# Convolutional token encoder, three attentions, ternary feed-forward and routed experts

A Trainium2 kernel in raw Bass, and a series of changes to it. Each change is traced through the code, then its result is given.

The kernel gives the tensor, vector, scalar, pool and sync engines one instruction queue each, and named semaphores order them. The tensor queue writes its products and transposes into the eight banks of `ps`, and the vector and scalar engines move the results to SBUF. Convolutions make the tokens, then three attention layers over five tokens follow, with a quantised feed-forward after the first, and then a routed expert stage. Inside the vector queue, `step` counts instructions on `dve_steps`, and `settle` waits until that count, less an optional number of the newest steps, has been reached. The tensor queue waits for counts such as `weighted`, `hq` and `zq` before it reads what the other engines wrote.

## The inputs

The reference program's inputs, by name, type and shape:

~~~text
x: float32 [64, 1, 750]
L0_tok_w1: float32 [32, 1, 15]
L0_tok_b1: float32 [32]
L0_tok_w2: float32 [64, 32, 7]
L0_tok_b2: float32 [64]
L0_tok_w3: float32 [256, 64, 9]
L0_tok_b3: float32 [256]
L0_tok_w4: float32 [256, 8, 3]
L0_tok_b4: float32 [256]
L0_tok_w5: float32 [256, 256, 1]
L0_tok_b5: float32 [256]
L0_tok_rope_freqs: float32 [8]
L0_tok_norm_w: float32 [256]
L0_attn_w_qkv: float32 [768, 256]
L0_attn_b_qkv: float32 [768]
L0_attn_w_o: float32 [256, 256]
L0_attn_b_o: float32 [256]
L0_ffn_w1: float32 [1024, 256]
L0_ffn_conv_w: float32 [1024, 1, 3]
L0_ffn_conv_b: float32 [1024]
L0_ffn_w2: float32 [256, 1024]
L1_attn_Wq: float32 [256, 256]
L1_attn_bq: float32 [256]
L1_attn_Wk: float32 [256, 256]
L1_attn_bk: float32 [256]
L1_attn_Wv: float32 [256, 256]
L1_attn_bv: float32 [256]
L1_attn_Wo: float32 [256, 256]
L1_attn_bo: float32 [256]
L1_ffn_ln1_g: float32 [256]
L1_ffn_ln1_b: float32 [256]
L1_ffn_ln2_g: float32 [256]
L1_ffn_ln2_b: float32 [256]
L1_ffn_wq: float32 [256, 256]
L1_ffn_bq: float32 [256]
L1_ffn_wk: float32 [256, 256]
L1_ffn_bk: float32 [256]
L1_ffn_wv: float32 [256, 256]
L1_ffn_bv: float32 [256]
L1_ffn_wo: float32 [256, 256]
L1_ffn_bo: float32 [256]
L1_ffn_gate_w: float32 [256, 8]
L1_ffn_gate_b: float32 [8]
L1_ffn_w1: float32 [8, 256, 1024]
L1_ffn_b1: float32 [8, 1024]
L1_ffn_w2: float32 [8, 1024, 256]
L1_ffn_b2: float32 [8, 256]
~~~

## The kernel

This version passes the check below. Parts that the changes do not touch are left out, as marked.

~~~python
from contextlib import ExitStack
import numpy as np
import concourse.bass as bass
from concourse import mybir
F32 = mybir.dt.float32
BF16 = mybir.dt.bfloat16
F32R = mybir.dt.float32r
I32 = mybir.dt.int32
ALU = mybir.AluOpType
ACT = mybir.ActivationFunctionType
AX = mybir.AxisListType
P = 128
B, L = 64, 750
T = 5
D = 256
KC = D // P
NT = 4
BT = B // NT
R = BT * T
N = B * T
C1, K1, S1 = 32, 15, 8
C2, K2, S2 = 64, 7, 4
K3, S3 = 9, 5
TM = P // C1
NG, NJ = 8, 3
WIN = NJ * TM * S1
L1, L2 = 94, 24
HA = 8
HB = 16
DB = D // HB
FF = 1024
FG = FF // P
E = 8
CAP = 128
ROUNDS = -(-N // CAP)
RING = 3
PRELOADS = 8
ROUND = 12582912.0
PI = float(np.pi)
TURN = [6.28125]
TURN.append(float((np.float32(2 * np.pi - TURN[0]).view(np.uint32) & np.uint32(0xFFFFF000)).view(np.float32)))
TURN.append(float(np.float32(2 * np.pi - TURN[0] - TURN[1])))
COLS = [("b1", 1), ("b2", 1), ("b3", 2), ("b4", 2), ("cw", 24), ("cb", 8),
        ("g1", 2), ("h1", 2), ("g2", 2), ("h2", 2),
        ("eb1", 64)]
ROWS = [("b5", D), ("nw", D), ("bo0", D), ("bo1", D), ("bo2", D),
        ("gb", E), ("fr", 8)]
CONST = [("ident", P), ("tpos", 1), ("rank", E), ("before", R), ("slot", E), ("slots", E * CAP)]
def places(table):
    at, out = 0, {}
    for name, n in table:
        out[name] = (at, n)
        at += n
    return out, at
COL, NCOL = places(COLS)
ROW, NROW = places(ROWS)
CON, NCON = places(CONST)
def tower(nc, a, out):
    with ExitStack() as ctx:
        def sb(name, shape, dt=F32):
            return ctx.enter_context(nc.sbuf_tensor(name, shape, dt))
        sems = {}
        def S(name):
            if name not in sems:
                sems[name] = ctx.enter_context(nc.semaphore(name))
            return sems[name]
        ps = ctx.enter_context(nc.psum_tensor("ps", [P, 8, 512], F32))
# ... lines 68 to 89 left out
        onesb = sb("onesb", [P, P], BF16)
        def col(name, i=0, p=slice(None)):
            at = COL[name][0] + i
            return cols[p, at:at + 1]
        def row(name):
            at, n = ROW[name]
            return rows[:, at:at + n]
        def cst(name, p=slice(None)):
            at, n = CON[name]
            return con[p, at:at + n]
        ident = cst("ident")
        ARENA = max(78 * B, 2 * FG * N)
# ... lines 102 to 111 left out
        X = sb("X", [R, NT, D])
        Y = sb("Y", [R, NT, D])
        Z = sb("Z", [R, NT, D])
        Zq = sb("Zq", [R, NT, D], BF16)
        ZT = sb("ZT", [P, KC, N])
        ZqT = sb("ZqT", [P, KC, N], BF16)
        QKV = sb("QKV", [P, T, 3, P])
        SC = sb("SC", [P, T, T, 8])
        smax = sb("smax", [P, T, 8])
        OT = sb("OT", [P, KC, N])
# ... lines 122 to 163 left out
        FFB = [3, 4, 5, 6, 7, 3, 4, 5]
        block = ctx.enter_context(nc.Block())
        def rounds(eng, work):
            work(0)
            eng.wait_ge(S("most"), 1)
            most_of_one = eng.value_load(mosti[0:1, 0:1], min_val=0, max_val=N)
            for r in range(1, ROUNDS):
                with eng.If(most_of_one > r * CAP):
                    work(r)
        @block.sync
        def _(sp):
            def load(dst, name, sem):
                sp.dma_start(dst, a[name]).then_inc(S(sem), 16)
            load(xw[:], "xw", "ld_x")
            load(w1[:], "w1", "ld_x")
# ... lines 179 to 196 left out
            def experts(r):
                for x in range(r * E, (r + 1) * E):
                    if x >= RING:
                        sp.wait_ge(S("down"), x - RING + 1)
                    sp.dma_start(ring1[:, x % RING], a["e1"][x % E]).then_inc(S(f"ld_e{x % RING}"), 16)
                    sp.dma_start(ring2[:, x % RING], a["e2"][x % E]).then_inc(S(f"ld_e{x % RING}"), 16)
# ... lines 203 to 209 left out
        def _(pool):
            n = [0]
            def step(ins):
                n[0] += 1
                ins.then_inc(S("pool_steps"), 1)
            def settle():
                pool.wait_ge(S("pool_steps"), n[0])
# ... lines 217 to 227 left out
            for w, (src, dst) in enumerate(((f1, f1q), (f2, f2q))):
# ... lines 229 to 232 left out
                settle()
                nc.gpsimd.tensor_scalar(dst[:], src[:], -1.0, None, ALU.max).then_inc(S("w_ternary"), 1)
            def add_bias(name, done, before):
                pool.wait_ge(S(done), before)
                nc.gpsimd.tensor_tensor(X[:], X[:], row(name).unsqueeze(1).to_broadcast([R, NT, D]),
                                        ALU.add).then_inc(S("residual"), 1)
# ... lines 239 to 251 left out
        def _(act):
            def copy_out(dst, src):
                return nc.scalar.activation(dst, src, ACT.Identity)
            loads = [0]
            def preload(func):
                nc.scalar.activation(warm[:, loads[0]:loads[0] + 1], con[0:1, 0:1], func)
                loads[0] += 1
# ... lines 259 to 291 left out
            for h in range(2):
                act.wait_ge(S("conv5_biased"), h + 1)
                nc.scalar.activation(Y[:, 2 * h:2 * h + 2, :], Y[:, 2 * h:2 * h + 2, :],
                                     ACT.Gelu).then_inc(S("h5"), 1)
            preload(ACT.Sqrt)
            for i in range(NT):
                act.wait_ge(S("roped"), i // 2 + 1)
                ins = nc.scalar.activation(junk[:, i], Z[:, i, :], ACT.Square, accum_out=ve[:, 0, i:i + 1])
            ins.then_inc(S("squares"), 1)
            def root(tag, m=1):
                act.wait_ge(S(tag + "_var"), 1)
                nc.scalar.activation(sd[:, 0:m], ve[:, 0:m], ACT.Sqrt, scale=4.0).then_inc(S(tag + "_root"), 1)
            def half_T(tag, affine=None):
                act.wait_ge(S(tag + "_turned"), 1)
                if affine:
                    nc.scalar.activation(ZT[:, 0, :], ps[:, 0, 0:N], ACT.Identity, bias=col(affine[1], 0),
                                         scale=col(affine[0], 0)).then_inc(S(tag + "_T"), 1)
                else:
                    copy_out(ZT[:, 0, :], ps[:, 0, 0:N]).then_inc(S(tag + "_T"), 1)
# ... lines 311 to 313 left out
            def attended(l):
                act.wait_ge(S("mixed"), 2 * l + 1)
                copy_out(OT[:].rearrange("p h (b t) -> p t h b", t=T)[:, 0:4],
                         ps[:, 5, :].rearrange("p (t h b) -> p t h b", t=4, h=2)).then_inc(S("mixed_T"), 1)
# ... lines 318 to 322 left out
            for g in range(FG):
                act.wait_ge(S("hid_scaled"), g + 1)
                nc.scalar.activation(hidc[:, g, :], hid[:, g, :], ACT.Identity, bias=col("cb", g),
                                     scale=cwq[:, 3 * g + 1:3 * g + 2]).then_inc(S("tap1"), 1)
            for g in range(FG):
                act.wait_ge(S("conv_done"), g + 1)
                nc.scalar.activation(hid[:, g, :], hidc[:, g, :], ACT.Silu).then_inc(S("silu"), 1)
            preload(ACT.Sqrt)
            def softmax_attention(l):
                preload(ACT.Exp)
                act.wait_ge(S("less"), l)
                nc.scalar.activation(SC[:], SC[:], ACT.Exp, scale=DB ** -0.5).then_inc(S("exp"), 1)
                preload(ACT.Sqrt)
                attended(l)
# ... lines 337 to 346 left out
            def experts(r):
                def gathered(x):
                    act.wait_ge(S("gathered"), x + 1)
                    if x >= 2:
                        act.wait_ge(S("up"), 2 * (x - 1))
                    for k in range(KC):
                        ins = nc.scalar.activation(xe[:, x % 2, k, :], ps[:, x % 2, k * CAP:(k + 1) * CAP],
                                                   ACT.Identity, bias=col("h2", k), scale=col("g2", k))
                    ins.then_inc(S("xe"), 1)
                gathered(r * E)
                for x in range(r * E, (r + 1) * E):
                    act.wait_ge(S("up"), 2 * x + 1)
                    if x >= 2:
                        act.wait_ge(S("down"), x - 1)
                    for g in range(4):
                        ins = nc.scalar.activation(mid[:, x % 2, g, :], ps[:, 2, g * CAP:(g + 1) * CAP], ACT.Relu,
                                                   bias=col("eb1", x % E * FG + g))
                    ins.then_inc(S("mid_a"), 1)
                    if x + 1 < (r + 1) * E:
                        gathered(x + 1)
            rounds(act, experts)
        @block.vector
        def _(dve):
            n = [0]
            def step(ins):
                n[0] += 1
                ins.then_inc(S("dve_steps"), 1)
            def settle(but=0):
                dve.wait_ge(S("dve_steps"), n[0] - but)
            V_ = nc.vector
            dve.wait_ge(S("ld_con"), 16)
            V_.tensor_copy(beforeb[:], cst("before", slice(0, R)))
            V_.tensor_copy(identb[:], ident).then_inc(S("const_bf"), 1)
            dve.wait_ge(S("ld_rows"), 16)
            for s in range(2):
                step(V_.tensor_scalar(ang[:, s, :], row("fr"), cst("tpos", slice(0, R)), None, ALU.mult))
            settle()
            step(V_.tensor_scalar(trn[:, 0, :], ang[:, 0, :], 1.0 / (2 * PI), 0.25, ALU.mult, ALU.add))
            step(V_.tensor_scalar(trn[:, 1, :], ang[:, 1, :], 1.0 / (2 * PI), None, ALU.mult))
            settle()
            step(V_.tensor_scalar(trn[:], trn[:], ROUND, None, ALU.add))
            settle()
            step(V_.tensor_scalar(trn[:], trn[:], ROUND, None, ALU.subtract))
            settle()
            for c in TURN:
                step(V_.scalar_tensor_tensor(out=ang[:], in0=trn[:], scalar=-c, in1=ang[:],
                                             op0=ALU.mult, op1=ALU.add))
                settle()
            step(V_.tensor_scalar(ang[:, 0, :], ang[:, 0, :], PI / 2, None, ALU.add))
            settle()
            V_.tensor_scalar(ang[:], ang[:], 3.1415925, -3.1415925, ALU.min, ALU.max).then_inc(S("angles"), 1)
            dve.wait_ge(S("ld_f1"), 16)
            V_.tensor_reduce(wsum[:, 0:1], f1[:], AX.X, ALU.add, apply_absolute_value=True)
            dve.wait_ge(S("ld_f2"), 16)
            V_.tensor_reduce(wsum[:, 1:2], f2[:], AX.X, ALU.add, apply_absolute_value=True).then_inc(S("w_sums"), 1)
            dve.wait_ge(S("w_total"), 1)
            step(V_.tensor_scalar(wiv[:], ps[:, 4, 0:2], 1.0 / (FF * D), 1e-5, ALU.mult, ALU.max))
            settle()
            step(V_.reciprocal(wsc[:], wiv[:]))
            settle()
            V_.tensor_scalar(cwq[:], cols[:, COL["cw"][0]:COL["cw"][0] + 24], wiv[:, 0:1], None,
                             ALU.mult).then_inc(S("w_scale"), 2)
            b5 = row("b5").unsqueeze(1).to_broadcast([R, 2, D])
            def b5_add(h):
                dve.wait_ge(S("conv5"), h + 1)
                V_.tensor_tensor(Y[:, 2 * h:2 * h + 2, :], ps[0:R, 2 + h, :].rearrange("p (i d) -> p i d", i=2),
                                 b5, ALU.add).then_inc(S("conv5_biased"), 1)
            dve.wait_ge(S("sincos"), 1)
            cosb = cs[:, 0, :].unsqueeze(1).to_broadcast([R, 2 * HB, 8])
            sinb = cs[:, 1, :].unsqueeze(1).to_broadcast([R, 2 * HB, 8])
            for h in range(2):
                b5_add(h)
                dve.wait_ge(S("h5"), h + 1)
                yv = Y[:, 2 * h:2 * h + 2].rearrange("p i (h k c) -> p (i h) k c", h=HB, c=2)
                zv = Z[:, 2 * h:2 * h + 2].rearrange("p i (h k c) -> p (i h) k c", h=HB, c=2)
# ... lines 422 to 427 left out
                step(V_.tensor_tensor(zv[:, :, :, 0], zv[:, :, :, 0], t0, ALU.subtract))
                V_.tensor_tensor(zv[:, :, :, 1], zv[:, :, :, 1], t1, ALU.add).then_inc(S("roped"), 1)
            def inverse_root(tag, m=1):
                r_, t_, v_, s_ = rs[:, 0:m], rt[:, 0:m], ve[:, 0:m], sd[:, 0:m]
                dve.wait_ge(S(tag + "_root"), 1)
                step(V_.reciprocal(rt[:, 0:m], sd[:, 0:m]))
                settle()
                step(V_.tensor_tensor(t_, t_, v_, ALU.mult))
                settle()
                step(V_.scalar_tensor_tensor(out=t_, in0=s_, scalar=0.25, in1=t_, op0=ALU.mult, op1=ALU.add))
                settle()
                step(V_.reciprocal(r_, t_))
                settle()
            dve.wait_ge(S("squares"), 1)
            V_.tensor_scalar(ve[:, 0], ve[:, 0], 1.0 / D, 1e-8, ALU.mult, ALU.add).then_inc(S("rms_var"), 1)
            inverse_root("rms")
# ... lines 444 to 447 left out
            def stats(tiles):
                for i in tiles:
                    step(V_.bn_stats(st[:, i, :], X[:, i, :]))
            def layernorm(tag, twice=False):
# ... lines 452 to 455 left out
                if twice:
                    step(V_.tensor_scalar(ve[:, 1], mv[:, :, 1], 1e-5, None, ALU.add))
                    settle()
                    V_.scalar_tensor_tensor(out=ve[:, 0], in0=ve[:, 1], scalar=1e-5, in1=mv[:, :, 1],
                                            op0=ALU.mult, op1=ALU.add).then_inc(S(tag + "_var"), 1)
                else:
                    V_.tensor_scalar(ve[:, 0], mv[:, :, 1], 1e-5, None, ALU.add).then_inc(S(tag + "_var"), 1)
                dve.wait_ge(S(tag + "_var"), 1)
                inverse_root(tag, 1 + twice)
                for i in range(NT):
                    V_.tensor_scalar(Z[:, i, :], X[:, i, :], mv[:, i, 0:1], rs[:, 0, i:i + 1],
                                     ALU.subtract, ALU.mult).then_inc(S(tag + "_z"), 1)
            def half_T(tag, affine=None):
                dve.wait_ge(S(tag + "_turned"), 2)
                if affine:
                    V_.tensor_scalar(ZT[:, 1, :], ps[:, 1, 0:N], col(affine[0], 1), col(affine[1], 1),
                                     ALU.mult, ALU.add).then_inc(S(tag + "_T"), 1)
                else:
                    V_.tensor_copy(ZT[:, 1, :], ps[:, 1, 0:N]).then_inc(S(tag + "_T"), 1)
            def add_out(sem, before, banks):
                dve.wait_ge(S("residual"), before // 2 + 1)
                for h in range(2):
                    dve.wait_ge(S(sem), before + h + 1)
                    step(V_.tensor_tensor(X[:, 2 * h:2 * h + 2, :],
                                          ps[0:R, banks + h, :].rearrange("p (i d) -> p i d", i=2),
                                          X[:, 2 * h:2 * h + 2, :], ALU.add))
                    settle()
                    stats((2 * h, 2 * h + 1))
            stats(range(NT))
            layernorm("ln0")
            half_T("ln0")
            def attention(l, heads, bank_out):
                hh = heads // 2
                dh = D // heads
                sc = SC[:, :, :, 0:hh] if hh < 8 else SC[:]
                def sums(i, j):
                    step(V_.tensor_reduce(sc[:, i, j], prod[:, i, j].rearrange("p i j (h d) -> p i j h d", d=dh),
                                          AX.X, ALU.add))
                for t in range(T):
                    now, past, upto = slice(t, t + 1), slice(0, t), slice(0, t + 1)
                    dve.wait_ge(S("qkv"), T * l + t + 1)
                    step(V_.tensor_tensor(QKV[:, t].rearrange("p c f -> p (c f)"), ps[:, t, 0:3 * P], bqkv[:, l, :],
                                          ALU.add))
                    if t:
                        settle(1)
                        sums(slice(t - 1, t), past)
                        if t > 1:
                            sums(slice(0, t - 1), slice(t - 1, t))
                    settle(min(t, 2))
                    step(V_.tensor_tensor(prod[:, t, upto], QKV[:, t, 0:1, :].to_broadcast([P, t + 1, P]),
                                          QKV[:, upto, 1, :], ALU.mult))
                    if t:
                        step(V_.tensor_tensor(prod[:, past, t], QKV[:, past, 0, :],
                                              QKV[:, now, 1, :].to_broadcast([P, t, P]), ALU.mult))
                settle()
                sums(slice(T - 1, T), slice(0, T))
                sums(slice(0, T - 1), slice(T - 1, T))
                settle()
                scv = sc
                if l:
                    step(V_.tensor_reduce(smax[:], scv.rearrange("p i j h -> p i h j"), AX.X, ALU.max))
                    settle()
                    V_.tensor_tensor(scv, scv, smax[:].unsqueeze(2).to_broadcast([P, T, T, hh]),
                                     ALU.subtract).then_inc(S("less"), 1)
                    dve.wait_ge(S("exp"), l)
                    step(V_.tensor_reduce(smax[:], scv.rearrange("p i j h -> p i h j"), AX.X, ALU.add))
                    settle()
                    step(V_.reciprocal(smax[:], smax[:]))
                    settle()
                    step(V_.tensor_tensor(scv, scv, smax[:].unsqueeze(2).to_broadcast([P, T, T, hh]), ALU.mult))
                    settle()
                for i in range(T):
                    V_.tensor_tensor(prod[:, i].rearrange("p j (h d) -> p j h d", h=hh),
                                     QKV[:, :, 2, :].rearrange("p j (h d) -> p j h d", h=hh),
                                     scv[:, i].unsqueeze(3).to_broadcast([P, T, hh, dh]),
                                     ALU.mult).then_inc(S("weighted"), 1)
                dve.wait_ge(S("mixed"), 2 * l + 2)
                V_.tensor_copy(OT[:].rearrange("p h (b t) -> p h b t", t=T)[:, :, :, 4],
                               ps[:, 6, 0:P].rearrange("p (h b) -> p h b", h=2)).then_inc(S("mixed_T"), 1)
                add_out("projected", 2 * l, bank_out)
            dve.wait_ge(S("ld_bqkv"), 32)
            attention(0, HA, 0)
            def act_scale(tag):
                step(V_.tensor_scalar(amax[:], amax[:], 1e-5, None, ALU.max))
                settle()
                step(V_.reciprocal(qs[:], amax[:]))
                step(V_.tensor_scalar(iv[:], amax[:], 1.0 / 127.0, None, ALU.mult))
                settle()
                step(V_.tensor_scalar(qs[:], qs[:], 127.0, None, ALU.mult))
                settle()
            def diagonal(sc, tag):
                V_.tensor_tensor(diag[:], ident[0:R, 0:R].unsqueeze(1).to_broadcast([R, NT, R]),
                                 sc[:].unsqueeze(2).to_broadcast([R, NT, R]), ALU.mult).then_inc(S(tag), 1)
            layernorm("ln1")
            dve.wait_ge(S("ln1_z"), NT)
            step(V_.tensor_reduce(amax[:], Z[:], AX.X, ALU.max, apply_absolute_value=True))
            settle()
            act_scale("zq")
            for i in range(NT):
                step(V_.tensor_scalar(Z[:, i, :], Z[:, i, :], qs[:, i:i + 1], ROUND, ALU.mult, ALU.add))
            settle()
            step(V_.tensor_scalar(Z[:], Z[:], ROUND, 127.0, ALU.subtract, ALU.min))
            settle()
            V_.tensor_scalar(Zq[:], Z[:], -128.0, None, ALU.max).then_inc(S("zq"), 1)
            diagonal(iv, "iv1_diag")
            dve.wait_ge(S("zq_turned"), 2)
# ... lines 562 to 565 left out
            def taps(g):
                return (hid[:, g, :].rearrange("p (b t) -> p b t", t=T),
                        hidc[:, g, :].rearrange("p (b t) -> p b t", t=T))
            for g in range(FG + 2):
                if g < FG:
                    dve.wait_ge(S("ff1"), g + 1)
                    V_.tensor_tensor(hid[:, g, :], ps[:, FFB[g], 0:N], bc[:], ALU.mult).then_inc(S("hid_scaled"), 1)
                if 1 <= g <= FG:
                    src, dst = taps(g - 1)
                    dve.wait_ge(S("tap1"), g)
# ... lines 576 to 578 left out
                if g >= 2:
                    src, dst = taps(g - 2)
                    dve.wait_ge(S("tap0"), g - 1)
                    V_.scalar_tensor_tensor(out=dst[:, :, 0:T - 1], in0=src[:, :, 1:T],
                                            scalar=cwq[:, 3 * g - 4:3 * g - 3], in1=dst[:, :, 0:T - 1],
                                            op0=ALU.mult, op1=ALU.add).then_inc(S("conv_done"), 1)
            for h in range(2):
                dve.wait_ge(S("silu"), FG // 2 * (h + 1))
                step(V_.tensor_reduce(bc[:] if h else mx1[:],
                                      hid[:, FG // 2 * h:FG // 2 * (h + 1)].rearrange("p g n -> p n g"), AX.X,
                                      ALU.max, apply_absolute_value=True))
            settle()
            V_.tensor_tensor(mx1[:], mx1[:], bc[:], ALU.max).then_inc(S("mx1"), 1)
            dve.wait_ge(S("mx1_turned"), 1)
            step(V_.tensor_reduce(amax[:], ps[0:R, 0, :].rearrange("p (i c) -> p i c", i=NT), AX.X, ALU.max))
            settle()
            act_scale("hq")
            diagonal(qs, "qs2_diag")
            step(V_.tensor_scalar(iv[:], iv[:], wiv[0:R, 1:2], None, ALU.mult))
            dve.wait_ge(S("qs2_bc"), 1)
            step(V_.tensor_copy(bc[:], ps[:, 1, 0:N]))
            settle()
            for g in range(FG + 2):
                if g < FG:
                    step(V_.tensor_tensor(hid[:, g, :], hid[:, g, :], bc[:], ALU.mult))
                if 1 <= g <= FG:
                    settle(1)
                    step(V_.tensor_scalar(hid[:, g - 1, :], hid[:, g - 1, :], 127.0, -128.0, ALU.min, ALU.max))
                if g >= 2:
                    settle(min(2, FG + 1 - g))
                    V_.tensor_scalar(hq[:, g - 2, :], hid[:, g - 2, :], ROUND, ROUND,
                                     ALU.add, ALU.subtract).then_inc(S("hq"), 1)
            for i in range(NT):
                dve.wait_ge(S("ff2"), i // 2 + 1)
                step(V_.scalar_tensor_tensor(out=X[:, i, :], in0=ps[0:R, 2 + i // 2, (i % 2) * D:(i % 2 + 1) * D],
                                             scalar=iv[:, i:i + 1], in1=X[:, i, :],
                                             op0=ALU.mult, op1=ALU.add))
                if i % 2:
                    settle()
                    stats((i - 1, i))
            layernorm("ln2")
            half_T("ln2")
            attention(1, HB, 0)
            layernorm("ln3", twice=True)
            half_T("ln3", ("g1", "h1"))
            attention(2, HB, 0)
            dve.sem_inc(S("attended2"), 1)
            layernorm("ln4")
            half_T("ln4", ("g2", "h2"))
            dve.wait_ge(S("logits"), 1)
            step(V_.tensor_tensor(lg[:], ps[0:R, 2, 0:NT * E].rearrange("p (i e) -> p i e", i=NT),
                                  row("gb").unsqueeze(1).to_broadcast([R, NT, E]), ALU.add))
            settle()
            step(V_.tensor_reduce(lm[:], lg[:], AX.X, ALU.max))
            settle()
            step(V_.tensor_tensor(lg[:], lg[:], lm[:].unsqueeze(2).to_broadcast([R, NT, E]), ALU.is_equal))
            settle()
            step(V_.tensor_tensor(lg[:], lg[:], cst("rank", slice(0, R)).unsqueeze(1).to_broadcast([R, NT, E]),
                                  ALU.mult))
            settle()
            step(V_.tensor_reduce(lm[:], lg[:], AX.X, ALU.max))
            settle()
            step(V_.tensor_tensor(ohb[:], lg[:], lm[:].unsqueeze(2).to_broadcast([R, NT, E]), ALU.is_equal))
            V_.tensor_tensor(oh[:], lg[:], lm[:].unsqueeze(2).to_broadcast([R, NT, E]),
                             ALU.is_equal).then_inc(S("onehot"), 1)
            step(V_.tensor_scalar(first[:], lm[:], -float(CAP), float(CAP * E), ALU.mult, ALU.add))
# ... lines 645 to 654 left out
            def experts(r):
# ... lines 656 to 668 left out
                V_.tensor_tensor(diag[:], ident[0:R, 0:R].unsqueeze(1).to_broadcast([R, NT, R]),
                                 key[:].unsqueeze(2).to_broadcast([R, NT, R]), ALU.mult).then_inc(S("key_diag"), 1)
                def chooser(x):
                    if x >= 2:
                        dve.wait_ge(S("gathered"), x - 1)
                    at = CON["slots"][0] + x % E * CAP
                    V_.tensor_tensor(perm[:, x % 2], con[0:R, at:at + CAP].unsqueeze(1).to_broadcast([R, NT, CAP]),
                                     key[:].unsqueeze(2).to_broadcast([R, NT, CAP]),
                                     ALU.is_equal).then_inc(S("perm"), 1)
                def chooser_T(x):
                    if x >= 2:
                        dve.wait_ge(S("scattered"), x - 1)
                    at = CON["slot"][0] + x % E
                    V_.tensor_scalar(permT[:, x % 2, :], keyb[:], con[:, at:at + 1], None,
                                     ALU.is_equal).then_inc(S("permT"), 1)
# ... lines 684 to 712 left out
        def _(pe):
            mm = nc.tensor.matmul
            pe.wait_ge(S("ld_x"), 32)
            for j in range(NJ):
                mm(ps[:, j, :], w1[:, j, :], xw[:], start=True, stop=True).then_inc(S("conv1"), 1)
            pe.wait_ge(S("ld_w2"), 16)
            pe.wait_ge(S("h1"), NJ)
            for q in range(3):
                for s in range(2):
                    ins = mm(ps[:, 3 + q, :], w2[:, s, :], H1[:, 8 * q + s:8 * q + s + 8, :],
                             start=(s == 0), stop=(s == 1))
                ins.then_inc(S("conv2"), 1)
# ... lines 725 to 727 left out
            for m in range(KC):
                for k in range(5):
                    ins = mm(ps[:, 6 + m, 0:N], w3[:, k, m * P:(m + 1) * P], H2[:, 2 * k:2 * k + 21:S3, :],
                             start=(k == 0), stop=(k == 4))
                ins.then_inc(S("conv3"), 1)
            pe.wait_ge(S("ones"), 1)
            pe.wait_ge(S("w_sums"), 1)
            mm(ps[:, 4, 0:2], ones[:], wsum[:], start=True, stop=True).then_inc(S("w_total"), 1)
            pe.wait_ge(S("ld_w4"), 16)
            for m in range(KC):
                pe.wait_ge(S("h3"), m + 1)
                for k in range(3):
                    ins = mm(ps[:, m, 0:N], w4[:, m, k, :], H3[:, m, k:k + T, :], start=(k == 0), stop=(k == 2))
                ins.then_inc(S("conv4"), 1)
            pe.wait_ge(S("ld_w5"), 16)
            pe.wait_ge(S("h4"), 2)
            def token_major(bank, lhs, rhs, sem, nk=KC):
                for i in range(NT):
                    for k in range(nk):
                        ins = mm(ps[0:R, bank + i // 2, (i % 2) * D:(i % 2 + 1) * D],
                                 lhs(k, i), rhs(k), start=(k == 0), stop=(k == nk - 1))
                    if i % 2:
                        ins.then_inc(S(sem), 1)
            def tile(x):
                return lambda k, i: x[:, k, i * R:(i + 1) * R]
            token_major(2, tile(H4), lambda k: w5[:, k, :], "conv5")
            def turn(src, tag, wait):
                pe.wait_ge(S("ld_con"), 16)
                for k in range(KC):
                    for i in range(NT):
                        if k == 0:
                            pe.wait_ge(S(wait), i + 1)
                        ins = nc.tensor.transpose(ps[:, k, i * R:(i + 1) * R], src[:, i, k * P:(k + 1) * P],
                                                  ident[0:R, 0:R])
                    ins.then_inc(S(tag), 1)
            turn(Z, "ln0_turned", "ln0_z")
            def attention(l, ln):
                pe.wait_ge(S(f"ld_a{l}"), 32)
                pe.wait_ge(S(ln + "_T"), 2)
                for t in range(T):
                    for k in range(KC):
                        for h in range(2):
                            ins = mm(ps[64 * h:64 * h + 64, t, 0:3 * P], ZT[:, k, t:N:T], wqkv[l][:, k, h, :],
                                     start=(k == 0), stop=(k == 1))
                    ins.then_inc(S("qkv"), 1)
                for i in range(T):
                    pe.wait_ge(S("weighted"), T * l + i + 1)
                    for j in range(T):
                        ins = mm(ps[:, 5 + i // 4, (i % 4) * P:(i % 4 + 1) * P], prod[:, i, j, :], ident,
                                 start=(j == 0), stop=(j == T - 1))
                    if i >= 3:
                        ins.then_inc(S("mixed"), 1)
                pe.wait_ge(S("mixed_T"), 2 * l + 2)
                token_major(0, tile(OT), lambda k: wo[l][:, k, :], "projected")
            attention(0, "ln0")
            pe.wait_ge(S("const_bf"), 1)
            pe.wait_ge(S("zq"), 1)
            for k in range(KC):
                for i in range(NT):
                    ins = nc.tensor.transpose(ps[:, k, :].bitcast(BF16)[:, i * R:(i + 1) * R],
                                              Zq[:, i, k * P:(k + 1) * P], identb[0:R, 0:R])
                ins.then_inc(S("zq_turned"), 1)
            pe.wait_ge(S("iv1_diag"), 1)
            mm(ps[:, 2, 0:N], ones[0:R, :], diag[:], start=True, stop=True).then_inc(S("iv1_bc"), 1)
            pe.wait_ge(S("zq_T"), 2)
            pe.wait_ge(S("w_ternary"), 2)
            for g in range(FG):
                if g >= 5:
                    pe.wait_ge(S("hid_scaled"), g - 4)
                for k in range(KC):
                    ins = mm(ps[:, FFB[g], 0:N], f1q[:, k * FF + g * P:k * FF + (g + 1) * P], ZqT[:, k, :],
                             start=(k == 0), stop=(k == 1))
                ins.then_inc(S("ff1"), 1)
            pe.wait_ge(S("mx1"), 1)
            for i in range(NT):
                ins = nc.tensor.transpose(ps[0:R, 0, i * P:(i + 1) * P], mx1[:, i * R:(i + 1) * R], ident)
            ins.then_inc(S("mx1_turned"), 1)
            pe.wait_ge(S("qs2_diag"), 1)
            mm(ps[:, 1, 0:N], ones[0:R, :], diag[:], start=True, stop=True).then_inc(S("qs2_bc"), 1)
            for g in range(FG):
                pe.wait_ge(S("hq"), g + 1)
                for i in range(NT):
                    ins = mm(ps[0:R, 2 + i // 2, i % 2 * D:(i % 2 + 1) * D], hq[:, g, i * R:(i + 1) * R],
                             f2q[:, g * D:(g + 1) * D], start=(g == 0 and i % 2 == 0), stop=True,
                             skip_group_check=True)
                    if g == FG - 1 and i % 2:
                        ins.then_inc(S("ff2"), 1)
            turn(Z, "ln2_turned", "ln2_z")
            attention(1, "ln2")
            turn(Z, "ln3_turned", "ln3_z")
            attention(2, "ln3")
            turn(Z, "ln4_turned", "ln4_z")
            pe.wait_ge(S("ld_gw"), 32)
            pe.wait_ge(S("ln4_T"), 2)
            for i in range(NT):
                for k in range(KC):
                    ins = mm(ps[0:R, 2, i * E:(i + 1) * E], ZT[:, k, i * R:(i + 1) * R], gw[:, k, :],
                             start=(k == 0), stop=(k == 1))
            ins.then_inc(S("logits"), 1)
            pe.wait_ge(S("onehot"), 1)
            for i in range(NT):
                ins = nc.tensor.transpose(ps[0:E, 3, i * R:(i + 1) * R], oh[:, i, :], ident[0:R, 0:R])
            ins.then_inc(S("oh_turned"), 1)
            for i in range(NT + 1):
                for j in range(min(i + 1, NT)):
                    ins = mm(ps[0:R, 4, i * E:(i + 1) * E], beforeb[:] if j == i else onesb[0:R, 0:R], ohb[:, j, :],
                             start=(j == 0), stop=(j == min(i, NT - 1)))
            ins.then_inc(S("ranks"), 1)
            def experts(r):
                pe.wait_ge(S("key_diag"), r + 1)
                if r:
                    pe.wait_ge(S("y_parts"), r * E)
                mm(ps[:, 5, 0:N], ones[0:R, :], diag[:], start=True, stop=True).then_inc(S("key_bc"), 1)
                def gather(x):
                    pe.wait_ge(S("perm"), x + 1)
                    if x >= 2:
                        pe.wait_ge(S("xe"), x - 1)
                    for k in range(KC):
                        for part, z in enumerate((zhi, zlo)):
                            for i in range(NT):
                                ins = mm(ps[:, x % 2, k * CAP:(k + 1) * CAP], z[:, i, k * P:(k + 1) * P],
                                         perm[:, x % 2, i, :], start=(part == 0 and i == 0),
                                         stop=(part == 1 and i == NT - 1))
                    ins.then_inc(S("gathered"), 1)
                def up(x):
                    pe.wait_ge(S(f"ld_e{x % RING}"), 32 * (x // RING + 1))
                    pe.wait_ge(S("xe"), x + 1)
                    for g in range(FG):
                        if x >= 1 and g % 4 == 0:
                            pe.wait_ge(S("mid_v" if g else "mid_a"), x)
                        for k in range(KC):
                            ins = mm(ps[:, 2 + g // 4, g % 4 * CAP:(g % 4 + 1) * CAP],
                                     ring1[:, x % RING, k, g * P:(g + 1) * P], xe[:, x % 2, k, :],
                                     start=(k == 0), stop=(k == 1))
                        if g % 4 == 3:
                            ins.then_inc(S("up"), 1)
                def down(x):
                    if x >= 2:
                        pe.wait_ge(S("y_parts"), x - 1)
                    for g in range(FG):
                        if g % 4 == 0:
                            pe.wait_ge(S("mid_v" if g else "mid_a"), x + 1)
                        ins = mm(ps[:, 4 + x % 2, 0:D], mid[:, x % 2, g, :], ring2[:, x % RING, g, :],
                                 start=(g == 0), stop=(g == FG - 1))
                    ins.then_inc(S("down"), 1)
                def scatter(x):
                    pe.wait_ge(S("permT"), x + 1)
                    pe.wait_ge(S("y_parts"), x + 1)
                    for i in range(NT):
                        for part, y in enumerate((yhi, ylo)):
                            ins = mm(ps[0:R, 6 + i // 2, i % 2 * D:(i % 2 + 1) * D],
                                     permT[:, x % 2, i * R:(i + 1) * R], y[:, x % 2, :],
                                     start=(x == 0 and i % 2 == 0 and part == 0), stop=True, skip_group_check=True)
                    ins.then_inc(S("scattered"), 1)
# ... lines 882 to 899 left out
def _turned(w):
    o, i = w.shape
    return np.ascontiguousarray(w.T.reshape(i // P, P, o).transpose(1, 0, 2))
def _halves(v):
    return v.reshape(-1, P).T
def _layout(x):
# ... lines 906 to 950 left out
    c = {
        "b1": np.tile(f["L0_tok_b1"], TM)[:, None], "b2": np.tile(f["L0_tok_b2"], 2)[:, None],
# ... lines 953 to 965 left out
    con = {
# ... lines 967 to 969 left out
        "slots": np.tile(np.arange(E * CAP), (P, 1)) * 1.0,
        "tpos": (p % T)[:, None] * 1.0, "rank": np.tile(E - np.arange(E), (P, 1)) * 1.0,
# ... lines 972 to 974 left out
def kernel(**inputs):
# ... lines 976 to 980 left out
    for name, v in _layout(inputs).items():
        arrays[f"in_{name}"] = v
        aps[name] = nc.dram_tensor(f"in_{name}", v.shape, _mybir.dt.from_np(v.dtype), kind="ExternalInput").ap()
    out = nc.dram_tensor("out", (B, T, D), F32, kind="ExternalOutput").ap()
# ... lines 985 to 988 left out
~~~

## The check

Each version is built for the chip and then run in the instruction-level simulator with its race detector on. The run must end, and the outputs must be finite and agree with the reference within bounds. A version can fail by a data race (a PSUM bank conflict among them), a semaphore race, a deadlock, NaN or inf, wrong values, a read of memory that it has not written, or a refusal by the build. The simulator fills memory that was never written with NaN and refuses most reads of bytes that still belong to an earlier tile.

## Change 1, to the kernel above

This one passes the check and is taken as given; some later changes start from it.

~~~diff
--- before.py
+++ after.py
@@ -34,6 +34,7 @@
 CAP = 128
 ROUNDS = -(-N // CAP)
 RING = 3
+AWAKE = 3
 PRELOADS = 8
 ROUND = 12582912.0
 PI = float(np.pi)
@@ -508,9 +509,11 @@
                         step(V_.tensor_tensor(prod[:, past, t], QKV[:, past, 0, :],
                                               QKV[:, now, 1, :].to_broadcast([P, t, P]), ALU.mult))
                 settle()
+                dve.sem_inc(S("attending"), 1)
                 sums(slice(T - 1, T), slice(0, T))
                 sums(slice(0, T - 1), slice(T - 1, T))
                 settle()
+                dve.sem_inc(S("attending"), 1)
                 scv = sc
                 if l:
                     step(V_.tensor_reduce(smax[:], scv.rearrange("p i j h -> p i h j"), AX.X, ALU.max))
@@ -524,6 +527,7 @@
                     settle()
                     step(V_.tensor_tensor(scv, scv, smax[:].unsqueeze(2).to_broadcast([P, T, T, hh]), ALU.mult))
                     settle()
+                dve.sem_inc(S("attending"), 1)
                 for i in range(T):
                     V_.tensor_tensor(prod[:, i].rearrange("p j (h d) -> p j h d", h=hh),
                                      QKV[:, :, 2, :].rearrange("p j (h d) -> p j h d", h=hh),
@@ -541,8 +545,8 @@
                 step(V_.reciprocal(qs[:], amax[:]))
                 step(V_.tensor_scalar(iv[:], amax[:], 1.0 / 127.0, None, ALU.mult))
                 settle()
-                step(V_.tensor_scalar(qs[:], qs[:], 127.0, None, ALU.mult))
-                settle()
+                V_.tensor_scalar(qs[:], qs[:], 127.0, None, ALU.mult).then_inc(S(tag + "_scale"), 1)
+                dve.wait_ge(S(tag + "_scale"), 1)
             def diagonal(sc, tag):
                 V_.tensor_tensor(diag[:], ident[0:R, 0:R].unsqueeze(1).to_broadcast([R, NT, R]),
                                  sc[:].unsqueeze(2).to_broadcast([R, NT, R]), ALU.mult).then_inc(S(tag), 1)
@@ -748,6 +752,11 @@
                                  lhs(k, i), rhs(k), start=(k == 0), stop=(k == nk - 1))
                     if i % 2:
                         ins.then_inc(S(sem), 1)
+            def awake(sem=None, value=0, products=AWAKE):
+                if sem:
+                    pe.wait_ge(S(sem), value)
+                for _ in range(products):
+                    mm(ps[:, 7, :], onesb[:], onesb[:].unsqueeze(1).to_broadcast([P, 4, P]), start=True, stop=True)
             def tile(x):
                 return lambda k, i: x[:, k, i * R:(i + 1) * R]
             token_major(2, tile(H4), lambda k: w5[:, k, :], "conv5")
@@ -781,6 +790,9 @@
                 token_major(0, tile(OT), lambda k: wo[l][:, k, :], "projected")
             attention(0, "ln0")
             pe.wait_ge(S("const_bf"), 1)
+            awake(products=4)
+            for sem, value in (("ln1_var", 1), ("ln1_root", 1), ("ln1_z", 1), ("ln1_z", NT), ("zq_scale", 1)):
+                awake(sem, value)
             pe.wait_ge(S("zq"), 1)
             for k in range(KC):
                 for i in range(NT):
@@ -798,11 +810,16 @@
                     ins = mm(ps[:, FFB[g], 0:N], f1q[:, k * FF + g * P:k * FF + (g + 1) * P], ZqT[:, k, :],
                              start=(k == 0), stop=(k == 1))
                 ins.then_inc(S("ff1"), 1)
-            pe.wait_ge(S("mx1"), 1)
+            pe.wait_ge(S("hid_scaled"), FG)
+            for g in range(FG):
+                awake("conv_done", g + 1)
+            awake("silu", FG)
+            awake("mx1", 1)
             for i in range(NT):
                 ins = nc.tensor.transpose(ps[0:R, 0, i * P:(i + 1) * P], mx1[:, i * R:(i + 1) * R], ident)
             ins.then_inc(S("mx1_turned"), 1)
-            pe.wait_ge(S("qs2_diag"), 1)
+            awake("mx1_turned", 1)
+            awake("qs2_diag", 1, 0)
             mm(ps[:, 1, 0:N], ones[0:R, :], diag[:], start=True, stop=True).then_inc(S("qs2_bc"), 1)
             for g in range(FG):
                 pe.wait_ge(S("hq"), g + 1)
@@ -812,10 +829,19 @@
                              skip_group_check=True)
                     if g == FG - 1 and i % 2:
                         ins.then_inc(S("ff2"), 1)
+            awake(products=4)
+            awake("ln2_var", 1)
+            awake("ln2_root", 1)
             turn(Z, "ln2_turned", "ln2_z")
             attention(1, "ln2")
+            awake(products=4)
+            awake("ln3_var", 1)
+            awake("ln3_root", 1)
             turn(Z, "ln3_turned", "ln3_z")
             attention(2, "ln3")
+            awake(products=4)
+            awake("ln4_var", 1)
+            awake("ln4_root", 1)
             turn(Z, "ln4_turned", "ln4_z")
             pe.wait_ge(S("ld_gw"), 32)
             pe.wait_ge(S("ln4_T"), 2)
~~~

## Change 2, to the kernel above

~~~diff
--- before.py
+++ after.py
@@ -501,7 +501,8 @@
                         sums(slice(t - 1, t), past)
                         if t > 1:
                             sums(slice(0, t - 1), slice(t - 1, t))
-                    settle(min(t, 2))
+                    else:
+                        settle()
                     step(V_.tensor_tensor(prod[:, t, upto], QKV[:, t, 0:1, :].to_broadcast([P, t + 1, P]),
                                           QKV[:, upto, 1, :], ALU.mult))
                     if t:
~~~

In `attention`, the change keeps a `settle()` between the `QKV[:, t]` add and the products only for `t == 0`, leaving later steps with the `settle(1)` before `sums`. Two things are to be checked: whether `settle(1)` covers the `prod` writes that `sums` reads, and whether the `QKV[:, t]` add is complete before the products read it when `t` is at least 1.

Let s be the count of vector steps before the loop over t. At t = 0 the add is s+1, `settle()` waits for it, and the product that writes slice (0, 0) of `prod` is s+2. At t = 1 the add is s+3, so `settle(1)` waits for s+2. The reduce in `sums`, step s+4, reads slice (0, 0), whose write is counted. In later steps the add is again the newest, so `settle(1)` covers both earlier products. The first place holds.

At t = 1 the next instruction reads `QKV[:, t, 0:1, :]`. The `else` is not taken, so the newest wait is still s+2, while s+3 writes that part of `QKV`. The Trainium skill's page "VectorE: DVE Perf Modes" says that the drain does not make a same-engine read after write safe. It also reports that one intervening op, as `sums` is here, removed the stale reads it measured. The check requires a counted wait or an explicit drain, and neither stands between the two, so the read of `QKV` is a data race.

Verdict: it fails with a data race.

Result: the version failed with a data race.

~~~text
RaceCondition: Single-core race (core 0)
READ(QKV) without proper synchronization with prior op WRITE(QKV) which is DVE instruction #62, but this READ is only synchronized with DVE instructions through #61.
Prior Instruction I-696 : DVE TensorTensor wait:S[qkv]>=2 out=[dt.float32@QKV_set+384:[[1920, 128], [1, 384]]] in=[dt.float32@ps_set+512:[[4096, 128], [1, 384]], dt.float32@bqkv_set:[[1152, 128], [1, 384]]] op=AluOpType.add  update:S[dve_steps]++1
Current Instruction I-699 : DVE TensorTensor out=[dt.float32@arena_set+640:[[5120, 128], [1, 256]]] in=[dt.float32@QKV_set+384:[[1920, 128], [0, 2], [1, 128]], dt.float32@QKV_set+128:[[1920, 128], [384, 2], [1, 128]]] op=AluOpType.mult  update:S[dve_steps]++1
~~~

## Change 3, on top of change 1

This one passes the check and is taken as given; a later change starts from it.

~~~diff
--- before.py
+++ after.py
@@ -769,6 +769,9 @@
                         ins = nc.tensor.transpose(ps[:, k, i * R:(i + 1) * R], src[:, i, k * P:(k + 1) * P],
                                                   ident[0:R, 0:R])
                     ins.then_inc(S(tag), 1)
+            for sem, value in (("h5", 1), ("roped", 1), ("roped", 2), ("squares", 1), ("rms_root", 1),
+                               ("ln0_var", 1), ("ln0_root", 1)):
+                awake(sem, value)
             turn(Z, "ln0_turned", "ln0_z")
             def attention(l, ln):
                 pe.wait_ge(S(f"ld_a{l}"), 32)
@@ -779,6 +782,12 @@
                             ins = mm(ps[64 * h:64 * h + 64, t, 0:3 * P], ZT[:, k, t:N:T], wqkv[l][:, k, h, :],
                                      start=(k == 0), stop=(k == 1))
                     ins.then_inc(S("qkv"), 1)
+                awake(products=4)
+                awake("attending", 3 * l + 1)
+                awake("attending", 3 * l + 2)
+                if l:
+                    awake("exp", l)
+                awake("attending", 3 * l + 3)
                 for i in range(T):
                     pe.wait_ge(S("weighted"), T * l + i + 1)
                     for j in range(T):
@@ -818,8 +827,7 @@
             for i in range(NT):
                 ins = nc.tensor.transpose(ps[0:R, 0, i * P:(i + 1) * P], mx1[:, i * R:(i + 1) * R], ident)
             ins.then_inc(S("mx1_turned"), 1)
-            awake("mx1_turned", 1)
-            awake("qs2_diag", 1, 0)
+            pe.wait_ge(S("qs2_diag"), 1)
             mm(ps[:, 1, 0:N], ones[0:R, :], diag[:], start=True, stop=True).then_inc(S("qs2_bc"), 1)
             for g in range(FG):
                 pe.wait_ge(S("hq"), g + 1)
@@ -829,19 +837,10 @@
                              skip_group_check=True)
                     if g == FG - 1 and i % 2:
                         ins.then_inc(S("ff2"), 1)
-            awake(products=4)
-            awake("ln2_var", 1)
-            awake("ln2_root", 1)
             turn(Z, "ln2_turned", "ln2_z")
             attention(1, "ln2")
-            awake(products=4)
-            awake("ln3_var", 1)
-            awake("ln3_root", 1)
             turn(Z, "ln3_turned", "ln3_z")
             attention(2, "ln3")
-            awake(products=4)
-            awake("ln4_var", 1)
-            awake("ln4_root", 1)
             turn(Z, "ln4_turned", "ln4_z")
             pe.wait_ge(S("ld_gw"), 32)
             pe.wait_ge(S("ln4_T"), 2)
~~~

## Change 4, on top of change 1

This one passes the check and is taken as given; a later change starts from it.

~~~diff
--- before.py
+++ after.py
@@ -769,6 +769,9 @@
                         ins = nc.tensor.transpose(ps[:, k, i * R:(i + 1) * R], src[:, i, k * P:(k + 1) * P],
                                                   ident[0:R, 0:R])
                     ins.then_inc(S(tag), 1)
+            for sem, value in (("h5", 1), ("roped", 1), ("roped", 2), ("squares", 1), ("rms_root", 1),
+                               ("ln0_var", 1), ("ln0_root", 1)):
+                awake(sem, value)
             turn(Z, "ln0_turned", "ln0_z")
             def attention(l, ln):
                 pe.wait_ge(S(f"ld_a{l}"), 32)
@@ -779,6 +782,12 @@
                             ins = mm(ps[64 * h:64 * h + 64, t, 0:3 * P], ZT[:, k, t:N:T], wqkv[l][:, k, h, :],
                                      start=(k == 0), stop=(k == 1))
                     ins.then_inc(S("qkv"), 1)
+                awake(products=4)
+                awake("attending", 3 * l + 1)
+                awake("attending", 3 * l + 2)
+                if l:
+                    awake("exp", l)
+                awake("attending", 3 * l + 3)
                 for i in range(T):
                     pe.wait_ge(S("weighted"), T * l + i + 1)
                     for j in range(T):
~~~

## Change 5, on top of change 4

~~~diff
--- before.py
+++ after.py
@@ -799,9 +799,6 @@
                 token_major(0, tile(OT), lambda k: wo[l][:, k, :], "projected")
             attention(0, "ln0")
             pe.wait_ge(S("const_bf"), 1)
-            awake(products=4)
-            for sem, value in (("ln1_var", 1), ("ln1_root", 1), ("ln1_z", 1), ("ln1_z", NT), ("zq_scale", 1)):
-                awake(sem, value)
             pe.wait_ge(S("zq"), 1)
             for k in range(KC):
                 for i in range(NT):
@@ -819,11 +816,7 @@
                     ins = mm(ps[:, FFB[g], 0:N], f1q[:, k * FF + g * P:k * FF + (g + 1) * P], ZqT[:, k, :],
                              start=(k == 0), stop=(k == 1))
                 ins.then_inc(S("ff1"), 1)
-            pe.wait_ge(S("hid_scaled"), FG)
-            for g in range(FG):
-                awake("conv_done", g + 1)
-            awake("silu", FG)
-            awake("mx1", 1)
+            pe.wait_ge(S("mx1"), 1)
             for i in range(NT):
                 ins = nc.tensor.transpose(ps[0:R, 0, i * P:(i + 1) * P], mx1[:, i * R:(i + 1) * R], ident)
             ins.then_inc(S("mx1_turned"), 1)
~~~

The change removes the `awake` calls between the first attention and `zq`, and replaces those between `ff1` and the `mx1` transposes, with their `hid_scaled` wait, by a wait on `mx1`. Two things are to be checked: whether `mx1` orders the vector reads of bank 7 before the `awake` after `mx1_turned`, and whether `zq` alone orders `add_out`'s reads before the `Zq` transposes overwrite banks 0 and 1.

`FFB[4]` is 7, so the vector engine reads bank 7 in the `tensor_tensor` that raises `hid_scaled` for g = 4. The scalar queue's `tap1` activations wait for `hid_scaled` at g + 1, the last of them for 8. The vector queue stops at `dve.wait_ge(S("tap1"), g)` up to g = 8, and passing it means that all eight bank reads have finished. The instruction that raises `mx1` stands later on that queue. The tensor queue waits for `mx1`, transposes into bank 0, and only then issues `awake("mx1_turned", 1)`. Its own earlier writes to bank 7 complete in program order.

`add_out` reads banks 0 and 1 in two adds, and `settle()` follows each, so the vector queue moves on only when that read is counted in `dve_steps`. The write of `Zq` that raises `zq` comes later on the same queue. `pe.wait_ge(S("zq"), 1)` therefore covers both reads before the transposes write those banks. Counts such as `ln1_z` are still raised, and one waiter fewer blocks nothing.

Verdict: it passes the check.

Result: the version passed the check.

## Change 6, to the kernel above

~~~diff
--- before.py
+++ after.py
@@ -371,8 +371,8 @@
             def step(ins):
                 n[0] += 1
                 ins.then_inc(S("dve_steps"), 1)
-            def settle(but=0):
-                dve.wait_ge(S("dve_steps"), n[0] - but)
+            def settle():
+                dve.wait_ge(S("dve_steps"), n[0])
             V_ = nc.vector
             dve.wait_ge(S("ld_con"), 16)
             V_.tensor_copy(beforeb[:], cst("before", slice(0, R)))
@@ -497,17 +497,17 @@
                     step(V_.tensor_tensor(QKV[:, t].rearrange("p c f -> p (c f)"), ps[:, t, 0:3 * P], bqkv[:, l, :],
                                           ALU.add))
                     if t:
-                        settle(1)
                         sums(slice(t - 1, t), past)
                         if t > 1:
                             sums(slice(0, t - 1), slice(t - 1, t))
-                    settle(min(t, 2))
+                    else:
+                        settle()
                     step(V_.tensor_tensor(prod[:, t, upto], QKV[:, t, 0:1, :].to_broadcast([P, t + 1, P]),
                                           QKV[:, upto, 1, :], ALU.mult))
                     if t:
                         step(V_.tensor_tensor(prod[:, past, t], QKV[:, past, 0, :],
                                               QKV[:, now, 1, :].to_broadcast([P, t, P]), ALU.mult))
-                settle()
+                    settle()
                 sums(slice(T - 1, T), slice(0, T))
                 sums(slice(0, T - 1), slice(T - 1, T))
                 settle()
@@ -602,10 +602,10 @@
                 if g < FG:
                     step(V_.tensor_tensor(hid[:, g, :], hid[:, g, :], bc[:], ALU.mult))
                 if 1 <= g <= FG:
-                    settle(1)
+                    dve.wait_ge(S("dve_steps"), n[0] - (2 if 2 <= g < FG else 1 if g < FG else 1))
                     step(V_.tensor_scalar(hid[:, g - 1, :], hid[:, g - 1, :], 127.0, -128.0, ALU.min, ALU.max))
                 if g >= 2:
-                    settle(min(2, FG + 1 - g))
+                    settle()
                     V_.tensor_scalar(hq[:, g - 2, :], hid[:, g - 2, :], ROUND, ROUND,
                                      ALU.add, ALU.subtract).then_inc(S("hq"), 1)
             for i in range(NT):
~~~

The change drops the `but` argument of `settle`, moves the waits in `attention` to the end of each step, and rewrites those in the `hid` loop. Two things are to be checked: whether the `wait_ge` before each clamp covers the multiply that wrote `hid[:, g - 1, :]`, and whether the `QKV[:, t]` add is complete before the products read it when `t` is at least 1.

Let m be the step count before the `hid` loop. Multiply 0 is m+1, multiply 1 is m+2, clamp 0 is m+3 and multiply 2 is m+4. At g = 1 the wait before the clamp is for m+1, and at g = 2 for m+2, which is multiply 1. For g from 2 to 7 the newest steps are multiply g, clamp g-2 and multiply g-1, so leaving out two reaches the needed multiply. At g = 8 there is no new multiply, and leaving out one reaches multiply 7. The first place holds.

Let s be the step count before the loop in `attention`. At t = 0 the add is s+1, the product is s+2, and the moved `settle()` waits for s+2. At t = 1 the add is s+3 and the reduce in `sums` is s+4. The product s+5 then reads `QKV[:, t, 0:1, :]`, which s+3 writes, with nothing waited for beyond s+2. One intervening op has been measured to remove such stale reads on a chip, but the check counts waits, so this is a data race on `QKV`.

Verdict: it fails with a data race.

Result: the version failed with a data race.

~~~text
RaceCondition: Single-core race (core 0)
READ(QKV) without proper synchronization with prior op WRITE(QKV) which is DVE instruction #62, but this READ is only synchronized with DVE instructions through #61.
Prior Instruction I-697 : DVE TensorTensor wait:S[qkv]>=2 out=[dt.float32@QKV_set+384:[[1920, 128], [1, 384]]] in=[dt.float32@ps_set+512:[[4096, 128], [1, 384]], dt.float32@bqkv_set:[[1152, 128], [1, 384]]] op=AluOpType.add  update:S[dve_steps]++1
Current Instruction I-699 : DVE TensorTensor out=[dt.float32@arena_set+640:[[5120, 128], [1, 256]]] in=[dt.float32@QKV_set+384:[[1920, 128], [0, 2], [1, 128]], dt.float32@QKV_set+128:[[1920, 128], [384, 2], [1, 128]]] op=AluOpType.mult  update:S[dve_steps]++1
~~~

## Change 7, on top of change 3

~~~diff
--- before.py
+++ after.py
@@ -799,9 +799,6 @@
                 token_major(0, tile(OT), lambda k: wo[l][:, k, :], "projected")
             attention(0, "ln0")
             pe.wait_ge(S("const_bf"), 1)
-            awake(products=4)
-            for sem, value in (("ln1_var", 1), ("ln1_root", 1), ("ln1_z", 1), ("ln1_z", NT), ("zq_scale", 1)):
-                awake(sem, value)
             pe.wait_ge(S("zq"), 1)
             for k in range(KC):
                 for i in range(NT):
@@ -819,24 +816,14 @@
                     ins = mm(ps[:, FFB[g], 0:N], f1q[:, k * FF + g * P:k * FF + (g + 1) * P], ZqT[:, k, :],
                              start=(k == 0), stop=(k == 1))
                 ins.then_inc(S("ff1"), 1)
-            pe.wait_ge(S("hid_scaled"), FG)
-            for g in range(FG):
-                awake("conv_done", g + 1)
-            awake("silu", FG)
-            awake("mx1", 1)
+            pe.wait_ge(S("mx1"), 1)
             for i in range(NT):
                 ins = nc.tensor.transpose(ps[0:R, 0, i * P:(i + 1) * P], mx1[:, i * R:(i + 1) * R], ident)
             ins.then_inc(S("mx1_turned"), 1)
             pe.wait_ge(S("qs2_diag"), 1)
             mm(ps[:, 1, 0:N], ones[0:R, :], diag[:], start=True, stop=True).then_inc(S("qs2_bc"), 1)
-            for g in range(FG):
-                pe.wait_ge(S("hq"), g + 1)
-                for i in range(NT):
-                    ins = mm(ps[0:R, 2 + i // 2, i % 2 * D:(i % 2 + 1) * D], hq[:, g, i * R:(i + 1) * R],
-                             f2q[:, g * D:(g + 1) * D], start=(g == 0 and i % 2 == 0), stop=True,
-                             skip_group_check=True)
-                    if g == FG - 1 and i % 2:
-                        ins.then_inc(S("ff2"), 1)
+            pe.wait_ge(S("hq"), 1)
+            token_major(2, tile(hq), lambda k: f2q[:, k * D:(k + 1) * D], "ff2", FG)
             turn(Z, "ln2_turned", "ln2_z")
             attention(1, "ln2")
             turn(Z, "ln3_turned", "ln3_z")
~~~

The change removes the `awake` calls around `ln1` and `ff1`, and replaces the second feed-forward product's loop over `g` by one wait on `hq` and a `token_major` call. Two things are to be checked: whether every slice of `hq` that `token_major` reads is complete after the wait for `hq` at 1, and whether its `start` flags keep both accumulations in each bank intact.

`token_major` runs `for k in range(nk)` with nk = 8 inside each i, so its first product reads slice 0 of `hq` and its second reads slice 1. The only wait on `hq` in front is `pe.wait_ge(S("hq"), 1)`. The vector queue raises `hq` once per slice: slice 0 at g = 2, and slice 1 at g = 3, behind a multiply of `hid`, a clamp and their waits. A 256-column product holds back the next one for only about 0.21 µs even on a cold clock, while the fp32 multiply over 320 columns alone takes about 0.49 µs. The second product therefore reads slice 1 before it has been written. Counts 2 to 8 are not waited for.

`start=(k == 0)` comes once for each i. In bank 2 the first product of i = 1 clears the written-bits of the whole bank in the quadrants that it writes. By then i = 0 has added all eight terms in its own 256 columns, and the Trainium skill's page "PSUM — Partial Sum Buffer" says that only bits are cleared, not data. Both sums stay intact; the unwritten read of `hq` ends the run.

Verdict: it reads memory that it has not written, or goes out of bounds.

Result: the version read memory that it had not written, or went out of bounds.

~~~text
RuntimeError: Attempt to read data for sbuf tensor hq (id: 43) accessed memory that's uninitialized
~~~
